# A change to a kernel

A Trainium2 kernel in raw Bass. Each change is traced through the code before it is run; then its result is given, and at the end why.

## The inputs

From the reference program:

~~~python
kernel_name = 'mk_adj_preln_d1_adj_r2_5d5061'
_drawn_inputs = setup_inputs
def setup_inputs(seed: int=0):
    np.random.seed(seed)
    _w = jnp.asarray
    def _rec_inputs():
        import jax
        import jax.numpy as jnp
        _gk = jax.random.key(seed)
        x = -0.0005207 + 1.001 * jax.random.normal(jax.random.fold_in(_gk, 1), (8, 1024, 128), jnp.float32)
        _a = jax.random.bernoulli(jax.random.fold_in(_gk, 2), 0.00195312, (8, 1024, 1024))
        _a = jnp.logical_or(_a, jnp.swapaxes(_a, -1, -2))
        _a = jnp.logical_or(_a, jnp.eye(1024, dtype=bool))
        adj = _a.astype(jnp.int32)
        return (x, adj)
    x, adj = _rec_inputs()
    def _L0_gnn_setup():
        import jax, jax.numpy as jnp
        import numpy as np
        B, N, IN_F, OUT_F, H, NUM_EDGE_TYPES = (16, 256, 128, 128, 8, 50)
        HEAD_DIM = OUT_F // H
        LN_EPS = 1e-05
        key = jax.random.key(seed)
        ks = jax.random.split(key, 8)
        x = jax.random.normal(ks[0], (B, N, IN_F), dtype=jnp.float32)
        adj = jax.random.randint(ks[1], (B, N, N), 0, 2, dtype=jnp.int32)
        edge_types = jax.random.randint(ks[2], (B, N, N), 0, NUM_EDGE_TYPES, dtype=jnp.int32)
        W = jax.random.normal(ks[3], (IN_F, OUT_F), dtype=jnp.float32) / np.sqrt(IN_F)
        a1 = jax.random.normal(ks[4], (HEAD_DIM,), dtype=jnp.float32) / np.sqrt(HEAD_DIM)
        a2 = jax.random.normal(ks[5], (HEAD_DIM,), dtype=jnp.float32) / np.sqrt(HEAD_DIM)
        edge_emb = jax.random.normal(ks[6], (NUM_EDGE_TYPES, H), dtype=jnp.float32) * 0.02
        edge_emb = edge_emb.at[0].set(0.0)
        ln_gamma = jnp.ones((OUT_F,), dtype=jnp.float32)
        ln_beta = jnp.zeros((OUT_F,), dtype=jnp.float32)
        return {'x': x, 'adj': adj, 'edge_types': edge_types, 'W': W, 'a1': a1, 'a2': a2, 'edge_emb': edge_emb, 'ln_gamma': ln_gamma, 'ln_beta': ln_beta}
    _L0_gnn_all = _L0_gnn_setup()
    _L0_gnn_in = {k: v for k, v in _L0_gnn_all.items() if k in ('W', 'a1', 'a2', 'edge_emb', 'ln_gamma', 'ln_beta')}
    del _L0_gnn_all
    return {'x': x, 'adj': adj, 'L0_gnn_W': _L0_gnn_in['W'], 'L0_gnn_a1': _L0_gnn_in['a1'], 'L0_gnn_a2': _L0_gnn_in['a2'], 'L0_gnn_edge_emb': _L0_gnn_in['edge_emb'], 'L0_gnn_ln_gamma': _L0_gnn_in['ln_gamma'], 'L0_gnn_ln_beta': _L0_gnn_in['ln_beta']}
def setup_inputs(seed=0):
    import zlib
    import numpy as np
    out = dict(_drawn_inputs(seed))
    spreads = {'L0_gnn_ln_gamma': (1.0, 0.2), 'L0_gnn_ln_beta': (0.0, 0.1)}
    factors = {'L0_gnn_edge_emb': 32.15}
    for name, (base, spread) in spreads.items():
        noise = np.random.default_rng([zlib.crc32(name.encode()), seed]).standard_normal(out[name].shape)
        drawn = base * np.exp(spread * noise) if base else spread * noise
        out[name] = jnp.asarray(drawn.astype(out[name].dtype))
    for name, factor in factors.items():
        out[name] = (out[name] * factor).astype(out[name].dtype)
    return out
~~~

## The kernel

This version passes the check below.

~~~python
import numpy as np
import concourse.bass as bass
from concourse import mybir
from contextlib import ExitStack
F32 = mybir.dt.float32
BF16 = mybir.dt.bfloat16
FP8 = mybir.dt.float8e4
U32 = mybir.dt.uint32
U8 = mybir.dt.uint8
ALU = mybir.AluOpType
ACT = mybir.ActivationFunctionType
AX = mybir.AxisListType
def gat_block(nc, x, adj, W, a1, a2, edge_emb, gamma, beta, out):
    Bn, N, F = x.shape
    H = edge_emb.shape[1]
    DH = F // H
    P = 128
    T = N // P
    R = 4
    K = T // R
    V = DH + 1
    C = 2 * V
    PARTS = 3
    CP = PARTS * C
    PITCH = 128
    BANK = 512
    NG = 4
    SLOPE = 0.2
    EPS = 1e-5
    BIG = float(2 ** 60)
    RHO_CAP = 100.0
    DVE_UNITS = [2, 1, 1, 1, 1, 1, 1, 2]
    DVE_G = sum(DVE_UNITS)
    ACT_G = H * T - DVE_G
    s1_rows = nc.dram_tensor("s1_rows", (2, H, N), F32, kind="Internal").ap()
    ctx = ExitStack()
    with ctx:
        def sb(name, shape, dt):
            return ctx.enter_context(nc.sbuf_tensor(name, shape, dt))
        def pb(name, shape, dt):
            return ctx.enter_context(nc.psum_tensor(name, shape, dt))
        def sem(name):
            return ctx.enter_context(nc.semaphore(name))
        ident = sb("ident", [P, P], F32)
        ones = sb("ones", [2 * H, P], F32)
        minus_half = sb("minus_half", [P, T], F32)
        w_sb = sb("w_sb", [P, F], F32)
        a12 = sb("a12", [P, 2, DH], F32)
        wa_prod = sb("wa_prod", [P, 2, F], F32)
        w_s = sb("w_s", [P, 2 * H], F32)
        edge = sb("edge", [P, H], F32)
        gam = sb("gam", [P, F], F32)
        bet = sb("bet", [P, F], F32)
        x_ln = sb("x_ln", [P, T, F], F32)
        x_res = sb("x_res", [P, T, F], F32)
        stats = sb("stats", [P, T, 6], F32)
        mv = sb("mv", [P, T, 2], F32)
        var = sb("var", [P, T], F32)
        rs = sb("rs", [P, T], F32)
        xn = sb("xn", [P, T, F], F32)
        hT = sb("hT", [P, N], F32)
        hsum = sb("hsum", [P, 1], F32)
        hsum_rep = sb("hsum_rep", [P, P], F32)
        sn = sb("sn", [P, T, 2 * H], F32)
        thr = [sb(f"thr{p}", [P, T, H], F32) for p in range(2)]
        bigs2 = [sb(f"bigs2{p}", [P, T, H], F32) for p in range(2)]
        wsum = [sb(f"wsum{p}", [P, H, V], F32) for p in range(2)]
        sT = sb("sT", [H, N], F32)
        smax = sb("smax", [2 * H, 1], F32)
        smax_diag = sb("smax_diag", [2 * H, H], F32)
        m_bc = sb("m_bc", [P, H], F32)
        expo = sb("expo", [P, 3, T, H], F32)
        bd = sb("bd", [P, 2, T, H], F32)
        rho = [sb(f"rho{p}", [P, T, H], F32) for p in range(2)]
        s1bc = sb("s1bc", [P, H, N], F32)
        xp = [sb(f"xp{p}", [P, T, H, PARTS, C], F32) for p in range(2)]
        adj8 = sb("adj8", [P, T, N], U8)
        mask = [sb(f"mask{p}", [P, K, N], U32) for p in range(2)]
        g = sb("g", [P, NG, K, N], U32)
        sumg = [sb(f"sumg{p}", [P, T, H, C], F32) for p in range(2)]
        summ = [sb(f"summ{p}", [P, T, H * V], F32) for p in range(2)]
        lone = sb("lone", [P, T], F32)
        num = sb("num", [P, T * H, V], F32)
        rden = sb("rden", [P, T * H], F32)
        agg = sb("agg", [P, T, F], F32)
        stats2 = sb("stats2", [P, T, 6], F32)
        mv2 = sb("mv2", [P, T, 2], F32)
        var2 = sb("var2", [P, T], F32)
        rs2 = sb("rs2", [P, T], F32)
        e_out = sb("e_out", [P, T, F], F32)
        acc = [pb(f"acc{q}", [P, T, PITCH], F32) for q in range(2)]
        mps = pb("mps", [P, 2, BANK], F32)
        fps = pb("fps", [P, 2 * BANK], F32)
        mps_flat = mps[:, :, :].rearrange("p a c -> p (a c)")
        g8 = g[:, :, :, :].bitcast(FP8).rearrange("p n k (i r) -> p n k i r", r=R)
        mask8 = [m[:, :, :].bitcast(FP8).rearrange("p k (i r) -> p k i r", r=R) for m in mask]
        xp16 = [q[:, :, :, :, :].bitcast(BF16).rearrange("p t h a (c w) -> p t h a c w", w=2)[:, :, :, :, :, 1]
                for q in xp]
        adj_w = adj8[:, :, :].bitcast(F32)
        const_ld = sem("const_ld")
        x_ln_ld = sem("x_ln_ld")
        x_res_ld = sem("x_res_ld")
        adj_ld = sem("adj_ld")
        s1_st = sem("s1_st")
        s1bc_ld = [sem(f"s1bc_ld{q}") for q in range(H // 2)]
        out_st = sem("out_st")
        ident_zero = sem("ident_zero")
        consts = sem("consts")
        waits_met = sem("waits_met")
        ws_prod = sem("ws_prod")
        ws_done = sem("ws_done")
        ln_stats = sem("ln_stats")
        ln_mv = sem("ln_mv")
        ln_var = sem("ln_var")
        ln_rs = sem("ln_rs")
        ln_done = sem("ln_done")
        hT_ps = sem("hT_ps")
        hT_done = sem("hT_done")
        hrep_done = sem("hrep_done")
        s_ps = sem("s_ps")
        sT_ps = sem("sT_ps")
        s_kept = sem("s_kept")
        thr_done = sem("thr_done")
        wsum_done = sem("wsum_done")
        sT_done = sem("sT_done")
        smax_done = sem("smax_done")
        diag_done = sem("diag_done")
        m_ps = sem("m_ps")
        m_done = sem("m_done")
        expo_step = sem("expo_step")
        exp_done = sem("exp_done")
        wh_ps = sem("wh_ps")
        values_done = sem("values_done")
        rest1 = sem("rest1")
        xp_done = sem("xp_done")
        mask_ps = sem("mask_ps")
        mask_done = sem("mask_done")
        gen_act = sem("gen_act")
        gen_dve = sem("gen_dve")
        g_done = sem("g_done")
        acc_done = sem("acc_done")
        sumg_done = sem("sumg_done")
        mterm_ps = sem("mterm_ps")
        summ_done = sem("summ_done")
        p_sub = sem("p_sub")
        p_lone = sem("p_lone")
        p_rho = sem("p_rho")
        p_add = sem("p_add")
        p_fix = sem("p_fix")
        p_rden = sem("p_rden")
        p_agg = sem("p_agg")
        p_stats = sem("p_stats")
        p_mv = sem("p_mv")
        p_var = sem("p_var")
        p_rs = sem("p_rs")
        p_gam = sem("p_gam")
        p_z = sem("p_z")
        p_exp = sem("p_exp")
        p_y = sem("p_y")
        p_out = sem("p_out")
        def nodes(ap2d):
            return ap2d.rearrange("(k p r) f -> p k r f", k=K, p=P)
        def tiles(t):
            return t.rearrange("p (k r) f -> p k r f", k=K)
        def graph(ap, b):
            return ap[b, :, :] if isinstance(b, int) else ap[bass.ds(b, 1), :, :].rearrange("a n f -> (a n) f")
        block = ctx.enter_context(nc.Block())
        def settle(eng):
            eng.sem_inc(waits_met, 1)
        def is_zero(n):
            return isinstance(n, int) and n == 0
        def each_batch(eng, batch):
            batch(0, 0, True, False)
            with eng.Fori(0, Bn // 2 - 1) as i:
                batch(i * 2 + 1, 1, True, True)
                batch(i * 2 + 2, 0, True, True)
            batch(Bn - 1, 1, False, True)
        @block.sync
        def _(sp):
            sp.dma_start(x_ln[:, :, :].rearrange("p (k r) f -> p k r f", k=K), nodes(x[0, :, :])).then_inc(x_ln_ld, 16)
            sp.dma_start(w_sb[:, :], W).then_inc(const_ld, 16)
            for c, v in enumerate((a1, a2)):
                sp.dma_start(a12[:, c, :], v.rearrange("(a d) -> a d", a=1).broadcast_to([P, DH])).then_inc(const_ld, 16)
            sp.dma_start(edge[:, :], edge_emb[1:2, :].broadcast_to([P, H])).then_inc(const_ld, 16)
            for t_, v in ((gam, gamma), (bet, beta)):
                sp.dma_start(t_[:, :], v.rearrange("(a d) -> a d", a=1).broadcast_to([P, F])).then_inc(const_ld, 16)
            def scores_out(n, p):
                sp.wait_ge(sT_done, n + 1)
                sp.dma_start(s1_rows[p, :, :], sT[:, :]).then_inc(s1_st, 16)
                sp.wait_ge(s1_st, (n + 1) * 16)
                for q in range(H // 2):
                    if not is_zero(n):
                        sp.wait_ge(gen_act, (n - 1) * ACT_G + ACT_G - sum(T - u for u in DVE_UNITS[2 * q + 2:]))
                        settle(sp)
                        sp.wait_ge(gen_dve, (n - 1) * DVE_G + sum(DVE_UNITS[:2 * q + 2]))
                        settle(sp)
                    sp.dma_start(s1bc[:, 2 * q:2 * q + 2, :],
                                 s1_rows[p:p + 1, 2 * q:2 * q + 2, :].broadcast_to([P, 2, N])).then_inc(s1bc_ld[q], 16)
            def load_x_ln(n):
                sp.wait_ge(ln_done, n)
                sp.dma_start(tiles(x_ln[:, :, :]), nodes(graph(x, n))).then_inc(x_ln_ld, 16)
            def store_out(n):
                sp.wait_ge(p_out, n + 1)
                sp.dma_start(nodes(graph(out, n)), tiles(x_res[:, :, :])).then_inc(out_st, 16)
            def load_x_res(n):
                if not is_zero(n):
                    sp.wait_ge(out_st, n * 16)
                sp.dma_start(tiles(x_res[:, :, :]), nodes(graph(x, n))).then_inc(x_res_ld, 16)
            scores_out(0, 0)
            def batch(b, p, front, post):
                if front:
                    load_x_ln(b + 1)
                if post:
                    store_out(b - 1)
                load_x_res(b)
                if front:
                    scores_out(b + 1, 1 - p)
            each_batch(sp, batch)
            store_out(Bn - 1)
            sp.wait_ge(out_st, Bn * 16)
        @block.gpsimd
        def _(pool):
            pool.memset(ident[:, :], 0.0).then_inc(ident_zero, 1)
            pool.memset(ones[:, :], 1.0).then_inc(consts, 1)
            pool.memset(minus_half[:, :], -0.5).then_inc(consts, 1)
            pool.wait_ge(ident_zero, 1)
            pool.affine_select(out=ident[:, :], in_=ident[:, :], compare_op=ALU.not_equal, fill=1.0, base=0,
                               pattern=[[-1, P]], channel_multiplier=1).then_inc(consts, 1)
            for w in wsum:
                pool.memset(w[:, :, DH:V], float(N)).then_inc(consts, 1)
            def load_adj(n):
                pool.dma_start(tiles(adj8[:, :, :]), nodes(graph(adj, n))).then_inc(adj_ld, 16)
            def inverse_roots(n, var_done, var_, rs_, done):
                pool.wait_ge(var_done, n + 1)
                pool.tensor_tensor(rs_[:, :], var_[:, :], minus_half[:, :], ALU.pow).then_inc(done, 1)
            load_adj(0)
            pool.wait_ge(consts, 5)
            inverse_roots(0, ln_var, var, rs, ln_rs)
            def batch(b, p, front, post):
                if front:
                    pool.wait_ge(mask_ps, (b + 1) * K)
                    load_adj(b + 1)
                if post:
                    inverse_roots(b - 1, p_var, var2, rs2, p_rs)
                if front:
                    inverse_roots(b + 1, ln_var, var, rs, ln_rs)
            each_batch(pool, batch)
            inverse_roots(Bn - 1, p_var, var2, rs2, p_rs)
        @block.tensor
        def _(pe):
            pe.wait_ge(consts, 5)
            def mask_transpose(n, k):
                if k:
                    pe.wait_ge(mask_done, n * K + k)
                else:
                    pe.wait_ge(adj_ld, (n + 1) * 16)
                    if not is_zero(n):
                        pe.wait_ge(summ_done, n * (T // 2))
                for t in range(T):
                    last = nc.tensor.transpose(mps_flat[:, t * P:(t + 1) * P], adj_w[:, t, k * P:(k + 1) * P], ident[:, :])
                last.then_inc(mask_ps, 1)
            def h_transpose(n):
                pe.wait_ge(ln_done, n + 1)
                if not is_zero(n):
                    pe.wait_ge(values_done, n * 4)
                for t in range(T):
                    last = nc.tensor.transpose(fps[:, t * P:(t + 1) * P], xn[:, t, :], ident[:, :])
                last.then_inc(hT_ps, 1)
            def scores(n):
                pe.wait_ge(hT_done, n + 1)
                if is_zero(n):
                    pe.wait_ge(ws_done, 2)
                for t in range(T):
                    nc.tensor.matmul(fps[:, t * 2 * H:(t + 1) * 2 * H], hT[:, t * P:(t + 1) * P], w_s[:, :],
                                     start=True, stop=True)
                pe.wait_ge(hrep_done, n + 1)
                nc.tensor.matmul(fps[:, P:2 * P], hsum_rep[:, :], w_sb[:, :], start=True, stop=True).then_inc(s_ps, 1)
            def scores_by_row(n):
                pe.wait_ge(s_kept, (n + 1) * 2)
                pe.wait_ge(wsum_done, n + 1)
                for t in range(T):
                    last = nc.tensor.transpose(fps[0:2 * H, t * P:(t + 1) * P], sn[:, t, :], ident[:, :])
                last.then_inc(sT_ps, 1)
            def largest(n):
                pe.wait_ge(diag_done, n + 1)
                nc.tensor.matmul(fps[:, 0:H], ones[:, :], smax_diag[:, :], start=True, stop=True).then_inc(m_ps, 1)
            def node_values(n):
                pe.wait_ge(m_done, n + 1)
                for t in range(T):
                    last = nc.tensor.matmul(fps[:, t * F:(t + 1) * F], hT[:, t * P:(t + 1) * P], w_sb[:, :],
                                            start=True, stop=True)
                last.then_inc(wh_ps, 1)
            def head(b, p, h):
                n = b * H + h
                pe.wait_ge(g_done, n + 1)
                if h >= 2 or not is_zero(b):
                    pe.wait_ge(sumg_done, n - 1)
                settle(pe)
                for t in range(T):
                    for j in range(T):
                        last = nc.tensor.matmul(acc[h % 2][:, t, 0:CP].rearrange("p (a c) -> p a c", a=PARTS),
                                                g8[:, h % NG, j // R, t * P:(t + 1) * P, j % R],
                                                xp16[p][:, j, h, :, :],
                                                start=(j == 0), stop=(j == T - 1))
                last.then_inc(acc_done, 1)
            def mterm(b, p, q):
                if q:
                    pe.wait_ge(summ_done, b * (T // 2) + q)
                else:
                    pe.wait_ge(mask_done, (b + 1) * K)
                settle(pe)
                for c in range(2):
                    t = 2 * q + c
                    for j in range(T):
                        last = nc.tensor.matmul(mps[:, c, 0:PARTS * H * V],
                                                mask8[p][:, j // R, t * P:(t + 1) * P, j % R],
                                                xp16[p][:, j, :, :, V:C].rearrange("p h a c -> p a h c"),
                                                start=(j == 0), stop=(j == T - 1))
                last.then_inc(mterm_ps, 1)
            h_transpose(0)
            scores(0)
            scores_by_row(0)
            largest(0)
            node_values(0)
            for k in range(K):
                mask_transpose(0, k)
            def batch(b, p, front, post):
                pe.wait_ge(xp_done, b + 1)
                for h in range(H):
                    head(b, p, h)
                    if h < T // 2:
                        mterm(b, p, h)
                    if front:
                        if h == 1:
                            h_transpose(b + 1)
                        elif h == 2:
                            scores(b + 1)
                        elif h == 3:
                            scores_by_row(b + 1)
                        elif h == 4:
                            largest(b + 1)
                            mask_transpose(b + 1, 0)
                        elif h == 5:
                            node_values(b + 1)
                            mask_transpose(b + 1, 1)
            each_batch(pe, batch)
        @block.scalar
        def _(act):
            def gen(b, p, h):
                n = b * H + h
                first = isinstance(b, int) and b == 0
                act.wait_ge(s1bc_ld[h // 2], (b + 1) * 16)
                if h == 0:
                    act.wait_ge(thr_done, (b + 1) * 2)
                if not (first and h < NG):
                    act.wait_ge(acc_done, n - NG + 1)
                settle(act)
                for j in range(DVE_UNITS[h], T):
                    nc.scalar.activation(g8[:, h % NG, j // R, :, j % R], s1bc[:, h, :], ACT.Relu,
                                         bias=bigs2[p][:, j, h:h + 1], scale=BIG, saturate=False).then_inc(gen_act, 1)
            def h_out(n):
                act.wait_ge(hT_ps, n + 1)
                nc.scalar.activation(hT[:, :], fps[:, :], ACT.Relu, accum_out=hsum[:, :]).then_inc(hT_done, 1)
            def h_rep(n):
                act.wait_ge(hT_done, n + 1)
                nc.scalar.activation(hsum_rep[:, :], hsum[:, :].broadcast_to([P, P]), ACT.Copy).then_inc(hrep_done, 1)
            def rows_out(n):
                act.wait_ge(sT_ps, n + 1)
                if not is_zero(n):
                    act.wait_ge(s1_st, n * 16)
                nc.scalar.activation(sT[:, :], fps[0:H, :], ACT.Copy).then_inc(sT_done, 1)
            def exps(n, p):
                act.wait_ge(expo_step, (n + 1) * 4)
                nc.scalar.activation(bd[:, :, :, :], expo[:, 0:2, :, :], ACT.Exp).then_inc(exp_done, 1)
                nc.scalar.activation(rho[p][:, :, :], expo[:, 2, :, :], ACT.Exp).then_inc(exp_done, 1)
            def out_exp(n):
                act.wait_ge(p_z, (n + 1) * T)
                nc.scalar.activation(e_out[:, :, :], agg[:, :, :], ACT.Exp, bias=1.0).then_inc(p_exp, 1)
            h_out(0)
            h_rep(0)
            rows_out(0)
            exps(0, 0)
            gen(0, 0, 0)
            gen(0, 0, 1)
            def batch(b, p, front, post):
                for h in range(H):
                    if front and h == 2:
                        h_out(b + 1)
                        h_rep(b + 1)
                    if front and h == 4:
                        rows_out(b + 1)
                    if h < H - 2:
                        gen(b, p, h + 2)
                    elif front:
                        gen(b + 1, 1 - p, h + 2 - H)
                    if post and h == 2:
                        out_exp(b - 1)
                    if front and h == 5:
                        exps(b + 1, 1 - p)
            each_batch(act, batch)
            out_exp(Bn - 1)
        @block.vector
        def _(dve):
            v = nc.vector
            def gen(b, p, h):
                n = b * H + h
                first = isinstance(b, int) and b == 0
                dve.wait_ge(s1bc_ld[h // 2], (b + 1) * 16)
                if not (first and h < NG):
                    dve.wait_ge(acc_done, n - NG + 1)
                settle(dve)
                for j in range(DVE_UNITS[h]):
                    v.tensor_scalar(g8[:, h % NG, j // R, :, j % R], s1bc[:, h, :], thr[p][:, j, h:h + 1], None,
                                    ALU.is_gt, saturate=False).then_inc(gen_dve, 1)
            def mask_g(b, p, h):
                dve.wait_ge(gen_act, b * ACT_G + sum(T - u for u in DVE_UNITS[:h + 1]))
                dve.wait_ge(gen_dve, b * DVE_G + sum(DVE_UNITS[:h + 1]))
                if h == 0:
                    dve.wait_ge(mask_done, (b + 1) * K)
                v.tensor_tensor(g[:, h % NG, :, :], g[:, h % NG, :, :], mask[p][:, :, :], ALU.bitwise_and).then_inc(g_done, 1)
            def sum_parts(b, p, h):
                dve.wait_ge(acc_done, b * H + h + 1)
                v.tensor_reduce(sumg[p][:, :, h, :], acc[h % 2][:, :, 0:CP].rearrange("p t (a c) -> p t c a", a=PARTS),
                                axis=AX.X, op=ALU.add).then_inc(sumg_done, 1)
            def sum_mterm(b, p, q):
                dve.wait_ge(mterm_ps, b * (T // 2) + q + 1)
                v.tensor_reduce(summ[p][:, 2 * q:2 * q + 2, :],
                                mps[:, :, 0:PARTS * H * V].rearrange("p t (a c) -> p t c a", a=PARTS),
                                axis=AX.X, op=ALU.add).then_inc(summ_done, 1)
            def mask_out(n, p, k):
                dve.wait_ge(mask_ps, n * K + k + 1)
                v.tensor_scalar(mask[p][:, k, :], mps_flat.bitcast(U32), 3, None,
                                ALU.logical_shift_left).then_inc(mask_done, 1)
            def ln_in(n):
                dve.wait_ge(x_ln_ld, (n + 1) * 16)
                for t in range(T):
                    v.bn_stats(stats[:, t, :], x_ln[:, t, :]).then_inc(ln_stats, 1)
                dve.wait_ge(ln_stats, (n + 1) * T)
                settle(dve)
                for t in range(T):
                    v.bn_aggr(mv[:, t, :], stats[:, t, :]).then_inc(ln_mv, 1)
                dve.wait_ge(ln_mv, (n + 1) * T)
                v.tensor_scalar(var[:, :], mv[:, :, 1], EPS, None, ALU.add).then_inc(ln_var, 1)
            def ln_out(n):
                dve.wait_ge(ln_rs, n + 1)
                if not is_zero(n):
                    dve.wait_ge(hT_ps, n)
                for t in range(T):
                    last = v.tensor_scalar(xn[:, t, :], x_ln[:, t, :], mv[:, t, 0:1], rs[:, t:t + 1],
                                           ALU.subtract, ALU.mult)
                last.then_inc(ln_done, 1)
            def keep_scores(n, p):
                dve.wait_ge(s_ps, n + 1)
                s = fps[:, 0:2 * H * T].rearrange("p (t c) -> p t c", t=T)
                v.tensor_tensor(sn[:, :, H:2 * H], s[:, :, H:2 * H],
                                edge[:, :].rearrange("p (a h) -> p a h", a=1).broadcast_to([P, T, H]), ALU.add).then_inc(s_kept, 1)
                v.tensor_copy(sn[:, :, 0:H], s[:, :, 0:H]).then_inc(s_kept, 1)
                v.tensor_copy(wsum[p][:, :, 0:DH], fps[:, P:2 * P].rearrange("p (h c) -> p h c", h=H)).then_inc(wsum_done, 1)
                dve.wait_ge(s_kept, (n + 1) * 2)
                v.tensor_scalar(thr[p][:, :, :], sn[:, :, H:2 * H], -1.0, None, ALU.mult).then_inc(thr_done, 1)
                v.tensor_scalar(bigs2[p][:, :, :], sn[:, :, H:2 * H], BIG, None, ALU.mult).then_inc(thr_done, 1)
            def row_max(n):
                dve.wait_ge(sT_done, n + 1)
                v.reduce_max(smax[:, :], fps[0:2 * H, :], axis=AX.X).then_inc(smax_done, 1)
                dve.wait_ge(smax_done, n + 1)
                v.tensor_scalar(smax_diag[:, :], ident[0:2 * H, H:2 * H], smax[:, 0:1], None, ALU.mult).then_inc(diag_done, 1)
            def exponents(n):
                dve.wait_ge(m_ps, n + 1)
                v.tensor_copy(m_bc[:, :], fps[:, 0:H]).then_inc(m_done, 1)
                dve.wait_ge(m_done, n + 1)
                m = m_bc[:, :].rearrange("p (a h) -> p a h", a=1).broadcast_to([P, T, H])
                if not is_zero(n):
                    dve.wait_ge(exp_done, n * 2)
                v.tensor_tensor(expo[:, 0, :, :], sn[:, :, H:2 * H], m, ALU.subtract).then_inc(expo_step, 1)
                v.tensor_tensor(expo[:, 2, :, :], sn[:, :, 0:H], m, ALU.add).then_inc(expo_step, 1)
                dve.wait_ge(expo_step, n * 4 + 2)
                v.tensor_scalar(expo[:, 1, :, :], expo[:, 0, :, :], SLOPE, None, ALU.mult).then_inc(expo_step, 1)
                v.tensor_scalar(expo[:, 2, :, :], expo[:, 2, :, :], RHO_CAP, 1.0 - SLOPE, ALU.min, ALU.mult).then_inc(expo_step, 1)
            def values(n, p):
                dve.wait_ge(wh_ps, n + 1)
                dve.wait_ge(exp_done, n * 2 + 2)
                wh = fps[:, :].rearrange("p (q c) -> p q c", c=DH)
                q = xp[p][:, :, :, 0, :].rearrange("p t h c -> p (t h) c")
                for c in range(2):
                    f = bd[:, c, :, :].rearrange("p t (h a) -> p (t h) a", a=1)
                    v.tensor_tensor(q[:, :, c * V:c * V + DH], wh, f.broadcast_to([P, T * H, DH]), ALU.mult).then_inc(values_done, 1)
                    v.tensor_copy(q[:, :, c * V + DH:(c + 1) * V], f).then_inc(values_done, 1)
            def split(n, p):
                w = [xp[p][:, :, :, a, :].rearrange("p t h c -> p (t h) c") for a in range(PARTS)]
                up = [xp16[p][:, :, :, a, :].rearrange("p t h c -> p (t h) c") for a in range(PARTS)]
                dve.wait_ge(values_done, (n + 1) * 4)
                v.tensor_tensor(w[1], w[0], up[0], ALU.subtract).then_inc(rest1, 1)
                dve.wait_ge(rest1, n + 1)
                v.tensor_tensor(w[2], w[1], up[1], ALU.subtract).then_inc(xp_done, 1)
            def combine(n, p):
                dve.wait_ge(sumg_done, (n + 1) * H)
                dve.wait_ge(summ_done, (n + 1) * (T // 2))
                sg = sumg[p][:, :, :, :].rearrange("p t h c -> p (t h) c")
                sm = summ[p][:, :, :].rearrange("p t (h c) -> p (t h) c", c=V)
                r = rho[p][:, :, :].rearrange("p t (h a) -> p (t h) a", a=1).broadcast_to([P, T * H, V])
                v.tensor_scalar(lone[:, :], summ[p][:, :, DH], 0.0, None, ALU.is_equal).then_inc(p_lone, 1)
                v.tensor_tensor(num[:, :, :], sg[:, :, 0:V], r, ALU.mult).then_inc(p_rho, 1)
                dve.wait_ge(p_lone, n + 1)
                v.tensor_tensor(sm, sm, sg[:, :, V:C], ALU.subtract).then_inc(p_sub, 1)
                dve.wait_ge(p_rho, n + 1)
                dve.wait_ge(p_sub, n + 1)
                v.tensor_tensor(num[:, :, :], num[:, :, :], sm, ALU.add).then_inc(p_add, 1)
                dve.wait_ge(p_add, n + 1)
                nt = num[:, :, :].rearrange("p (t h) c -> p t (h c)", t=T)
                for t in range(T):
                    v.scalar_tensor_tensor(nt[:, t, :], wsum[p][:, :, :].rearrange("p h c -> p (h c)"), lone[:, t:t + 1],
                                           nt[:, t, :], ALU.mult, ALU.add).then_inc(p_fix, 1)
                dve.wait_ge(p_fix, (n + 1) * T)
                v.reciprocal(rden[:, :], num[:, :, DH]).then_inc(p_rden, 1)
                dve.wait_ge(p_rden, n + 1)
                v.tensor_tensor(agg[:, :, :].rearrange("p t (h c) -> p (t h) c", c=DH), num[:, :, 0:DH],
                                rden[:, :].rearrange("p (q a) -> p q a", a=1).broadcast_to([P, T * H, DH]),
                                ALU.mult).then_inc(p_agg, 1)
            def out_stats(n):
                dve.wait_ge(p_agg, n + 1)
                for t in range(T):
                    v.bn_stats(stats2[:, t, :], agg[:, t, :]).then_inc(p_stats, 1)
                dve.wait_ge(p_stats, (n + 1) * T)
                settle(dve)
                for t in range(T):
                    v.bn_aggr(mv2[:, t, :], stats2[:, t, :]).then_inc(p_mv, 1)
                dve.wait_ge(p_mv, (n + 1) * T)
                v.tensor_scalar(var2[:, :], mv2[:, :, 1], EPS, None, ALU.add).then_inc(p_var, 1)
            def out_norm(n):
                for t in range(T):
                    v.scalar_tensor_tensor(agg[:, t, :], agg[:, t, :], mv2[:, t, 0:1], gam[:, :], ALU.subtract,
                                           ALU.mult).then_inc(p_gam, 1)
                dve.wait_ge(p_rs, n + 1)
                dve.wait_ge(p_gam, (n + 1) * T)
                for t in range(T):
                    v.scalar_tensor_tensor(agg[:, t, :], agg[:, t, :], rs2[:, t:t + 1], bet[:, :], ALU.mult,
                                           ALU.add).then_inc(p_z, 1)
            def out_elu(n):
                dve.wait_ge(p_z, (n + 1) * T)
                dve.wait_ge(x_res_ld, (n + 1) * 16)
                v.scalar_tensor_tensor(x_res[:, :, :], agg[:, :, :], -1.0, x_res[:, :, :], ALU.max, ALU.add).then_inc(p_y, 1)
                dve.wait_ge(p_y, n + 1)
                dve.wait_ge(p_exp, n + 1)
                v.scalar_tensor_tensor(x_res[:, :, :], e_out[:, :, :], 1.0, x_res[:, :, :], ALU.min, ALU.add).then_inc(p_out, 1)
            dve.wait_ge(const_ld, 6 * 16)
            for c in range(2):
                v.tensor_tensor(wa_prod[:, c, :].rearrange("p (h d) -> p h d", h=H),
                                w_sb[:, :].rearrange("p (h d) -> p h d", h=H),
                                a12[:, c:c + 1, :].broadcast_to([P, H, DH]), ALU.mult).then_inc(ws_prod, 1)
            dve.wait_ge(ws_prod, 2)
            v.tensor_reduce(w_s[:, :], wa_prod[:, :, :].rearrange("p c (h d) -> p (c h) d", h=H), axis=AX.X,
                            op=ALU.add).then_inc(ws_done, 1)
            v.tensor_scalar(bet[:, :], bet[:, :], -1.0, None, ALU.add).then_inc(ws_done, 1)
            dve.wait_ge(ws_done, 2)
            ln_in(0)
            ln_out(0)
            keep_scores(0, 0)
            row_max(0)
            exponents(0)
            gen(0, 0, 0)
            values(0, 0)
            split(0, 0)
            for k in range(K):
                mask_out(0, 0, k)
            def batch(b, p, front, post):
                for h in range(H):
                    if front and h == 3:
                        keep_scores(b + 1, 1 - p)
                    if front and h == 5:
                        exponents(b + 1)
                    if h < H - 1:
                        gen(b, p, h + 1)
                    mask_g(b, p, h)
                    if h:
                        sum_parts(b, p, h - 1)
                    if 0 < h <= T // 2:
                        sum_mterm(b, p, h - 1)
                    if post:
                        if h == 0:
                            combine(b - 1, 1 - p)
                            out_stats(b - 1)
                        if h == 1:
                            out_norm(b - 1)
                        if h == 3:
                            out_elu(b - 1)
                    if front:
                        if h == 0:
                            ln_in(b + 1)
                        if h == 1:
                            ln_out(b + 1)
                        if h == 4:
                            row_max(b + 1)
                        if h in (5, 6):
                            mask_out(b + 1, 1 - p, h - 5)
                        if h == 6:
                            values(b + 1, 1 - p)
                        if h == 7:
                            split(b + 1, 1 - p)
                            gen(b + 1, 1 - p, 0)
                sum_parts(b, p, H - 1)
            each_batch(dve, batch)
            combine(Bn - 1, 1)
            out_stats(Bn - 1)
            out_norm(Bn - 1)
            out_elu(Bn - 1)
_INS = ['x', 'adj', 'L0_gnn_W', 'L0_gnn_a1', 'L0_gnn_a2', 'L0_gnn_edge_emb', 'L0_gnn_ln_gamma', 'L0_gnn_ln_beta']
def kernel(**inputs):
    import concourse.bacc as _bacc
    from concourse.bass_utils import run_bass_kernel_spmd as _run
    nc = _bacc.Bacc("TRN2", target_bir_lowering=False, num_devices=1)
    arrays, args = {}, []
    for name in _INS:
        a = np.ascontiguousarray(inputs[name])
        arrays[f"in_{name}_dram"] = a
        args.append(nc.dram_tensor(f"in_{name}_dram", a.shape, mybir.dt.from_np(a.dtype), kind="ExternalInput").ap())
    o = nc.dram_tensor("out_0_dram", inputs['x'].shape, F32, kind="ExternalOutput").ap()
    gat_block(nc, *args, o)
    r = _run(nc, [arrays], core_ids=[0])
    return r.results[0]["out_0_dram"]
~~~

## The check

Each version is built for the chip and then run in the instruction-level simulator with its race detector on. The run must end, and the outputs must be finite and agree with the reference within bounds. A version can fail by a data race, a semaphore race, a deadlock, NaN or inf, wrong values, a read of memory that it has not written, or a refusal by the build. The simulator fills memory that was never written with NaN and refuses most reads of bytes that still belong to an earlier tile. The race detector takes semaphore waits and drains, with what follows from them, as order. Queue order serves between TensorE's matmuls and transposes, except in the row-tile case below; on another engine it does not order a compute instruction's write after an earlier compute instruction's read, whatever the distance. It also counts as data races, when nothing orders them, two engines on one PSUM bank and 32-partition quadrant, reads included; two matmuls from different row tiles of one tiling mode into one bank and quadrant; and two Pool instructions in which different Q7 cores both read or both write the same 16 partitions, the cores being counted from each operand's start partition. A wait on an engine's compute instruction covers its earlier compute instructions. Most reads of SBUF or PSUM bytes last written under another tensor's name are refused, padding included.

## Change 1, to the kernel above

~~~diff
--- before.py
+++ after.py
@@ -210,11 +210,10 @@
             def batch(b, p, front, post):
                 if front:
                     load_x_ln(b + 1)
+                    scores_out(b + 1, 1 - p)
                 if post:
                     store_out(b - 1)
                 load_x_res(b)
-                if front:
-                    scores_out(b + 1, 1 - p)
             each_batch(sp, batch)
             store_out(Bn - 1)
             sp.wait_ge(out_st, Bn * 16)
@@ -240,10 +239,10 @@
                 if front:
                     pool.wait_ge(mask_ps, (b + 1) * K)
                     load_adj(b + 1)
+                if front:
+                    inverse_roots(b + 1, ln_var, var, rs, ln_rs)
                 if post:
                     inverse_roots(b - 1, p_var, var2, rs2, p_rs)
-                if front:
-                    inverse_roots(b + 1, ln_var, var, rs, ln_rs)
             each_batch(pool, batch)
             inverse_roots(Bn - 1, p_var, var2, rs2, p_rs)
         @block.tensor
@@ -331,17 +330,18 @@
                     if h < T // 2:
                         mterm(b, p, h)
                     if front:
-                        if h == 1:
+                        if h == 0:
                             h_transpose(b + 1)
+                        elif h == 1:
+                            scores(b + 1)
                         elif h == 2:
-                            scores(b + 1)
+                            scores_by_row(b + 1)
                         elif h == 3:
-                            scores_by_row(b + 1)
+                            largest(b + 1)
                         elif h == 4:
-                            largest(b + 1)
+                            node_values(b + 1)
                             mask_transpose(b + 1, 0)
                         elif h == 5:
-                            node_values(b + 1)
                             mask_transpose(b + 1, 1)
             each_batch(pe, batch)
         @block.scalar
@@ -384,18 +384,18 @@
             gen(0, 0, 1)
             def batch(b, p, front, post):
                 for h in range(H):
-                    if front and h == 2:
-                        h_out(b + 1)
-                        h_rep(b + 1)
-                    if front and h == 4:
-                        rows_out(b + 1)
                     if h < H - 2:
                         gen(b, p, h + 2)
                     elif front:
                         gen(b + 1, 1 - p, h + 2 - H)
-                    if post and h == 2:
+                    if front and h == 0:
+                        h_out(b + 1)
+                        h_rep(b + 1)
+                    if front and h == 2:
+                        rows_out(b + 1)
+                    if post and h == 4:
                         out_exp(b - 1)
-                    if front and h == 5:
+                    if front and h == 4:
                         exps(b + 1, 1 - p)
             each_batch(act, batch)
             out_exp(Bn - 1)
@@ -505,6 +505,7 @@
                 dve.wait_ge(p_rho, n + 1)
                 dve.wait_ge(p_sub, n + 1)
                 v.tensor_tensor(num[:, :, :], num[:, :, :], sm, ALU.add).then_inc(p_add, 1)
+            def normalise(n, p):
                 dve.wait_ge(p_add, n + 1)
                 nt = num[:, :, :].rearrange("p (t h) c -> p t (h c)", t=T)
                 for t in range(T):
@@ -564,42 +565,47 @@
                 mask_out(0, 0, k)
             def batch(b, p, front, post):
                 for h in range(H):
-                    if front and h == 3:
+                    if front and h == 2:
                         keep_scores(b + 1, 1 - p)
-                    if front and h == 5:
+                    if front and h == 4:
                         exponents(b + 1)
                     if h < H - 1:
                         gen(b, p, h + 1)
                     mask_g(b, p, h)
+                    if front and h == 0:
+                        ln_in(b + 1)
                     if h:
                         sum_parts(b, p, h - 1)
                     if 0 < h <= T // 2:
                         sum_mterm(b, p, h - 1)
-                    if post:
-                        if h == 0:
-                            combine(b - 1, 1 - p)
-                            out_stats(b - 1)
-                        if h == 1:
-                            out_norm(b - 1)
-                        if h == 3:
-                            out_elu(b - 1)
                     if front:
                         if h == 0:
-                            ln_in(b + 1)
-                        if h == 1:
                             ln_out(b + 1)
-                        if h == 4:
+                        if h == 3:
                             row_max(b + 1)
                         if h in (5, 6):
                             mask_out(b + 1, 1 - p, h - 5)
+                        if h == 5:
+                            values(b + 1, 1 - p)
                         if h == 6:
-                            values(b + 1, 1 - p)
+                            split(b + 1, 1 - p)
                         if h == 7:
-                            split(b + 1, 1 - p)
                             gen(b + 1, 1 - p, 0)
+                    if post:
+                        if h == 1:
+                            combine(b - 1, 1 - p)
+                        if h == 2:
+                            normalise(b - 1, 1 - p)
+                        if h == 3:
+                            out_stats(b - 1)
+                        if h == 4:
+                            out_norm(b - 1)
+                        if h == 5:
+                            out_elu(b - 1)
                 sum_parts(b, p, H - 1)
             each_batch(dve, batch)
             combine(Bn - 1, 1)
+            normalise(Bn - 1, 1)
             out_stats(Bn - 1)
             out_norm(Bn - 1)
             out_elu(Bn - 1)
~~~

### Trace

1. Hunks in order.
 - SP: `scores_out(b + 1, 1 - p)` moves ahead of `store_out` and `load_x_res` (sT, s1_rows, s1bc, x_res).
 - Pool: `inverse_roots(b + 1, ...)` moves ahead of the post one (var, rs, var2, rs2).
 - PE: the front chain moves up one head: h_transpose at h 0, scores 1, scores_by_row 2, largest 3, node_values 4 (fps, two banks).
 - ACT: h_out and h_rep at h 0 after `gen`, rows_out at 2, out_exp and exps at 4.
 - DVE: `combine` is cut in two, with `normalise` reading wsum, lone and num. keep_scores at h 2, exponents 4, ln_in and ln_out 0, row_max 3, values 5, split 6. Post work: combine 1, normalise 2, out_stats 3, out_norm 4, out_elu 5.
 - Tail: `normalise(Bn - 1, 1)` is added.
 Constants: Bn=8, T=8, K=2, H=8, ACT_G=54, DVE_G=10.

2. Does SP deadlock? In batch 0 it runs load_x_ln(1), scores_out(1), load_x_res(0). scores_out(1) at q=3 waits gen_act >= 54 and gen_dve >= 10. Those come from ACT h 5 and DVE h 6 of batch 0. In batch b, DVE passes h 5 through out_elu(b-1), which needs `x_res_ld` b*16. That load was issued at the end of SP batch b-1, after store_out(b-2), whose p_out came at DVE h 5 of batch b-1. No cycle forms. DVE h 7 `gen(b + 1, 1 - p, 0)` needs of SP only s1bc_ld[0], issued after heads 0 and 1. In batch 7 there is no front, so store_out(6) and load_x_res(7) follow directly.

3. Does Pool block? In batch b it waits mask_ps (b+1)*2, met in the previous batch, then ln_var from DVE h 0, then p_var from DVE h 3. ln_out at DVE h 0 waits ln_rs, which Pool now produces before waiting for p_var. With the former order this placement would have closed a cycle; the Pool hunk opens it.

4. PE, ACT and DVE at h 0, b=1. DVE: gen(1), mask_g(0), ln_in(2), ln_out(2). PE: head 0, mterm 0, h_transpose(2), on ln_done 3 and values_done 8 (from batch 0). ACT: gen(2), then h_out(2) on hT_ps 3. At h 1, PE runs head 1, mterm 1 (summ_done 5, from DVE h 1), then scores(2). At DVE h 2, keep_scores waits s_ps 3, which needs nothing later than DVE h 1. PE h 2 takes g_done for head 2, then s_kept 6 and wsum_done 3. ACT rows_out at h 2 follows gen(4), which needs head 0. DVE row_max at h 3 waits sT_done 3. PE largest at h 3 waits diag_done 3. DVE exponents at h 4 waits m_ps 3; PE node_values waits m_done 3. All resolve.

5. Later heads. ACT h 4: gen(6), out_exp on p_z 8 from DVE out_norm at h 4, then exps on expo_step 12 from the start of DVE h 4. out_norm needs p_rs, from p_var at h 3. DVE values at h 5 waits wh_ps 3 and exp_done 6; out_elu then waits p_exp. mask_transpose(2,0) at PE h 4 waits summ_done 8, from sum_mterm(3) at DVE h 4; mask_out at DVE h 5 and 6 follows. No wait is left hanging.

6. fps sharing. Every change of user still carries its wait: hT_done before scores, s_kept and wsum_done before scores_by_row, sT_done before row_max (so ACT and DVE do not read the bank together), diag_done before largest, m_done before node_values, values_done before the next h_transpose. No PSUM conflict arises.

7. SBUF buffers.
 - hsum: h_out(2) rewrites it after h_rep(1) read it. hT_ps follows scores(1) on PE, which waited hrep_done.
 - rho[1-p]: exps(b+1) overwrites what combine(b-1) read at h 1; expo_step from h 4 covers that.
 - agg: normalise(b-1) writes after out_elu(b-2) waited p_exp and p_y.
 - num and rden: out_stats(b-2) waited p_agg. e_out: out_exp waits p_z, which follows out_elu(b-2).
 - thr and bigs2 [1-p]: batch b-1 readers finished before mask_g(b-1, 7) passed.
 - sumg and summ [1-p]: combine(b-1) ends before batch b+1 writes that parity.

8. wsum remains. Is its parity still enough once normalise is late? keep_scores(b+1, 1-p) does `v.tensor_copy(wsum[p][:, :, 0:DH], fps[:, P:2 * P]...).then_inc(wsum_done, 1)` with local p equal to 1-p. normalise(b-1, 1-p) does `v.scalar_tensor_tensor(nt[:, t, :], wsum[p][...], lone[:, t:t + 1], ...)` on the same buffer. For b=1 both are wsum[0]: graph 2 writes it, graph 0 reads it. Formerly combine(0) read it at h 0, before keep_scores at h 3, and the p_fix wait ordered that. Now keep_scores opens h 2 and normalise closes h 2. So graph 0 is corrected with graph 2's sums.

9. Does that show in values? The term is wsum * lone. lone is 1 only where summ at column DH is 0. The adjacency includes the identity, so every row sums at least one positive exponential; lone is 0 and wsum is finite. The product vanishes, and the comparison would not see the wrong batch.

10. Is the wsum write ordered before that read? Both are on DVE. Waits issued after the copy, b=1:
 - `s_kept` 6: incremented by the two instructions before the copy, so it does not cover it.
 - gen(3): s1bc_ld[1] and acc_done 8, both from earlier work.
 - mask_g(2): gen_act and gen_dve for heads up to 2. gen_dve needs 10+4=14, met by gen(2) at h 1, issued before keep_scores; gen(3) is not required.
 - sum_parts(1): acc_done 10, head 1. sum_mterm(1): mterm_ps 6. On PE both precede scores(2), hence s_ps.
 - normalise: p_add 1, from h 1.
 `wsum_done` is waited on only by PE scores_by_row, whose outputs DVE first waits for in row_max at h 3. settle increments waits_met, which nobody awaits.
 So no semaphore orders the copy before the read. The Trainium skill, in the VectorE page, says the drain after an operation is not a data-visibility fence and that same-engine read-after-write needs a semaphore. It also reports that one intervening operation removed the staleness on silicon. Here several intervene, but the stated check takes waits and drains as order, and there is neither.

11. New operands are unchanged in shape and engine. The tail calls combine(7), normalise(7), with wsum[1] last written for graph 7, long covered.

12. Weighing: no deadlock, values survive because lone is zero, PSUM is ordered. The fault met is wsum[1-p], written by keep_scores(b+1) and read by normalise(b-1) at h 2 of batches 1 to 6 with no wait between. A data race is forecast. The doubt is whether the detector accepts queue distance on VectorE for a read after a write; if it does, the version would pass with right numbers.

Verdict before the run: it fails with a data race (chance of passing: 24 in 100).

### Result

The version failed with a data race.

~~~text
RaceCondition: Single-core race (core 0)
READ(wsum0) without proper synchronization with prior op WRITE(wsum0) which is DVE instruction #164, but this READ is only synchronized with DVE instructions through #163.
Prior Instruction I-3825 : DVE TensorCopy out=[dt.float32@wsum0_set:[[136, 128], [17, 8], [1, 16]]] in=[dt.float32@fps_set+128:[[1024, 128], [1, 128]]]  update:S[wsum_done]++1
Current Instruction I-3851 : DVE TensorScalarPtr wait:S[p_add]>=R[DVE_tmp_3730] out=[dt.float32@num_set:[[1088, 128], [1, 136]]] in=[dt.float32@wsum0_set:[[136, 128], [1, 136]], dt.float32@lone_set:[[8, 128], [1, 1]], dt.float32@num_set:[[1088, 128], [1, 136]]] op0=AluOpType.mult reverse0=False op1=AluOpType.add reverse1=False apply_transpose=False is_tensor_scalar_addr=False is_scalar_tensor_tensor=True is_tensor_tensor_scan=False negate_second_output=False  update:S[p_fix]++1
~~~

## Trying a fix

Steps 8 and 10 found this: write #164, I-3825, is keep_scores copying into wsum0; read I-3851, in normalise, waits p_add and reaches only #163. A bare wsum_done wait would leave graph 2's sums there, so normalise must run before keep_scores.

~~~diff
--- before.py
+++ after.py
@@ -566,4 +566,6 @@
             def batch(b, p, front, post):
                 for h in range(H):
+                    if post and h == 2:
+                        normalise(b - 1, 1 - p)
                     if front and h == 2:
                         keep_scores(b + 1, 1 - p)
@@ -595,6 +597,4 @@
                         if h == 1:
                             combine(b - 1, 1 - p)
-                        if h == 2:
-                            normalise(b - 1, 1 - p)
                         if h == 3:
                             out_stats(b - 1)
~~~

normalise(b - 1) now reads its own graph's wsum, and its p_fix wait orders those reads before keep_scores overwrites them. It needs only p_add from head 1, so no cycle forms, and counts, buffers and the one-head split from combine stay. Batch 7 still runs it through post. The remaining risk is a second race in the advanced front or delayed post work that the early stop hid; the recount of mv2, rs2, agg and rho finds waits for all. Chance of passing: 88 in 100.

The patched version passed the check.

The run confirms that finishing the wsum reads before `keep_scores` refills the buffer clears the check; the patched version was not run on a chip. The patch cures the fault for the check and restores each graph's own sums. "the one-head split from combine stay" is wrong in effect: nothing on DVE now stands between `combine` and `normalise`, so the gap is given up. "must run before" holds for the `p_fix` loop only. `keep_scores` placed after `normalise` in head 2 was another place (not run).

## Why change 1 failed

The rule, from the check's text, is that only waits and drains order a DVE read after a DVE write. Before the change, `combine` read wsum at h 0 and waited `p_fix` before `keep_scores` at h 3, and the write for its own graph was covered by PE's `wsum_done` wait and then `sT_done` in `row_max`.

On these inputs a chip's values would not change (not run). A row with no neighbour, which these inputs do not have, would get the wrong graph's sum.

On a chip. Only the checker objects to this; by the code and the pages no harm to the result on a chip follows (not run).

The trace in hindsight. The forecast was right. Step 8 found the late read of the other graph's wsum, and step 10 decided the case by listing the DVE waits between copy and read. The result settles step 12's doubt: queue distance on VectorE does not count for this read after a write. Step 9's view that the values would survive was not tested, because the run stopped at the race, and the patched version no longer reads the other graph's sums.

To carry over. When a consumer is split off and moved later past the producer that refills its two-slot buffer, check which graph's data it now reads, and whether a wait covers that very write rather than the instruction just before it.
